# A change to a kernel

A Trainium2 kernel in raw Bass. Each change is traced through the code before it is run; then its result is given, and at the end why.

## The inputs

From the reference program:

~~~python
kernel_name = 'mk_prb_d1_jaxref_r4_40ec00'
~~~

The reference program's inputs, by name, type and shape:

~~~text
L0_attn_x: float32 [4, 512, 512]
L0_attn_wq: float32 [512, 512]
L0_attn_wk: float32 [512, 256]
L0_attn_wv: float32 [512, 256]
L0_attn_wo: float32 [512, 512]
L0_ffn_W_up: float32 [2048, 512]
L0_ffn_W_gate: float32 [2048, 512]
L0_ffn_W_down: float32 [512, 2048]
~~~

## The kernel

This version passes the check below. Parts that the changes do not touch are left out, as marked.

~~~python
import concourse.bass as bass
from concourse import mybir
from contextlib import ExitStack
import numpy as np
F32 = mybir.dt.float32
F16 = mybir.dt.float16
U32 = mybir.dt.uint32
ALU = mybir.AluOpType
ACT = mybir.ActivationFunctionType
AX = mybir.AxisListType
RMAX = bass.bass_isa.ReduceOp.max
RADD = bass.bass_isa.ReduceOp.add
P = 128
B, S, D = 4, 512, 512
H, KV, HD = 16, 8, 32
HA = H + KV
E = 2048
C = D // P
T = S // P
ET = E // P
STK = 3 * HD
ROWS = STK + 2
EPS = 1e-5
X_UP = 11
W_UP = 14
MAX_DOWN = 9
H_DOWN = 4
MAX_GROUPS = H * T // 2
def build(nc, x, wq, wk, wv, wo, w_up_t, w_gate_t, w_down_t, rope_c, rope_s, ident_in, out):
    ctx = ExitStack()
    with ctx:
        def sb(name, shape, dt):
            return ctx.enter_context(nc.sbuf_tensor(name, shape, dt))
        def sem(name):
            return ctx.enter_context(nc.semaphore(name))
        def as16(ap):
            return ap.bitcast(F16)
        x_v = x.rearrange("b (t p) d -> b p t d", p=P)
        out_v = out.rearrange("b (t p) d -> b p t d", p=P)
        t_up = sb("t_up", [P, C, E], F16)
        t_gate = sb("t_gate", [P, C, E], F16)
        w_qkv = sb("w_qkv", [P, 2, C, 1024], F16)
        w_o = sb("w_o", [P, 2, C, D], F16)
        ident = sb("identity", [P, P], F16)
# ... lines 45 to 48 left out
        x_in = sb("x_in", [P, T, D], F32)
        late = sb("late", [P, 8192], F32)
        t_down = as16(late[:, 0:4096]).rearrange("p (e d) -> p e d", e=ET)
        a_tok = as16(late[:, 4096:6144]).rearrange("p (s t d) -> p s t d", s=2, t=T)
        y = late[:, 6144:8192].rearrange("p (t d) -> p t d", t=T)
        hid_raw = sb("hid_raw", [P, 8192], F32)
        hid = as16(hid_raw[:, :]).rearrange("p (s e n) -> p s e n", s=2, e=ET)
# ... lines 56 to 62 stand in the diff
        rope_a = p32[:, 0, 0:HA * HD].rearrange("p (h d) -> p h d", d=HD)
        rope_b = p32[:, 1, 0:HA * HD].rearrange("p (h d) -> p h d", d=HD)
        xs32 = ph[:, 0, :, :].rearrange("p a b -> p (a b)").bitcast(F32).rearrange(
            "p (n d) -> p n d", n=2)
        x_tok = ph[:, 1, :, :].rearrange("p a (s d) -> p (a s) d", s=1).rearrange(
# ... lines 68 to 80 stand in the diff
        rden = sb("rden", [P, T, 1], F32)
        mx = sb("mx", [P, T, H], F32)
        m_tok = sb("m_tok", [P, T, 2, H], F16)
        m_row = sb("m_row", [2 * H, S], F16)
# ... lines 85 to 91 stand in the diff
        theta = sb("theta", [P, 3], F32)
        ntheta = sb("ntheta", [P, 3], F32)
        wmax = sb("wmax", [P, 4], F32)
        wmax_all = sb("wmax_all", [P, 4], F32)
        wpow = sb("wpow", [P, 4], F32)
        winv = sb("winv", [P, 4], F32)
# ... lines 98 to 100 left out
        minus_half = sb("minus_half", [P, T], F32)
        SC, TANH, CD, CA = (coef[:, n:n + 1] for n in (0, 1, 2, 3))
# ... lines 103 to 108 stand in the diff
            absmax_done absmax_all winv_done whi_done wlo_done
            sum_part sum_done sum_all theta_done neg_done up_t gate_t down_t coef_done setup
# ... lines 111 to 118 left out
        (const_in, wq_in, wk_in, wv_in, wo_in, x_in_s, y_in, y_out,
# ... lines 120 to 126 left out
         up_ready, gate_ready, tanh_done, t1_done, h32_ready, hid_done,
         rden_done, e_done, ef_done, attn_done,
# ... lines 129 to 134 stand in the diff
            with eng.Fori(1, H // 2) as i:
                pair(b, i)
        def ge(eng, s, value):
            if not isinstance(value, int) or value > 0:
                eng.wait_ge(s, value)
        @block.sync
        def _(sp):
            sp.dma_start(x_in[:], x_v[0]).then_inc(x_in_s, 16)
            for w, s_in, lo, n in ((wq, wq_in, 0, 512), (wk, wk_in, 512, 256), (wv, wv_in, 768, 256)):
                sp.dma_start(w_raw[:, :, lo:lo + n], w.rearrange("(c p) n -> p c n", p=P)).then_inc(s_in, 16)
# ... lines 145 to 155 stand in the diff
            for c in range(C):
                sp.dma_start(hid_v[:, c * 4:c * 4 + 4, :], down_v[:, c * 4:c * 4 + 4, :]).then_inc(down_in[c], 16)
            def rows_of_maxima(b):
                sp.wait_ge(m_row_s, b + 1)
                for part_ in range(2):
                    sp.dma_start(stk[STK + part_:STK + part_ + 1, 0:H, :],
# ... lines 162 to 172 stand in the diff
                    sp.dma_start(out_v[b - 1, :, t, :], y[:, t, :]).then_inc(y_out, 16)
            sp.wait_ge(y_out, (B - 1) * T * 16)
            sp.dma_start(y, x_v[B - 1]).then_inc(y_in, 16)
# ... lines 176 to 179 left out
        def layernorm_rstd(pool, b=0):
            pool.wait_ge(eps_done, b + 1)
            nc.gpsimd.tensor_tensor(rstd[:, 1, :], rstd[:, 0, :], minus_half[:], ALU.pow).then_inc(pow_done, 1)
        def layernorm_lo(pool, b):
            for t in range(T):
# ... lines 185 to 197 stand in the diff
                                    ALU.mult).then_inc(hid_done, 1)
            pool.wait_ge(hid_done, 2 * n + 1)
            nc.gpsimd.tensor_tensor(hid[:, 1, e, :], h32[:, j, :], hid[:, 0, e, :],
                                    ALU.subtract).then_inc(hid_done, 1)
        def attn_pool(pool, n, j, h):
            pool.wait_ge(ef_done, n + 1)
            nc.gpsimd.tensor_tensor(norm_a[:], norm_e[:, j], norm_f[:, j], ALU.add)
            hi = a_tok[:, 0, :, bass.ts(h, HD)]
            lo = a_tok[:, 1, :, bass.ts(h, HD)]
# ... lines 207 to 209 left out
        def pair_pool(b, i):
            pool = nc.gpsimd
            n = (b * (H // 2) + i) * 2
            if isinstance(i, int) and i == 0:
                ge(pool, aT_ready, b * T)
# ... lines 215 to 220 stand in the diff
            attn_pool(pool, b * H + H - 1, 1, H - 1)
        @block.gpsimd
        def _(pool):
            nc.gpsimd.memset(one[:], 1.0).then_inc(setup, 1)
# ... lines 225 to 242 stand in the diff
                last_head_pool(pool, b)
        def weight_parts():
            return [(w_raw[:, :, lo:lo + n], (w_qkv[:, 0, :, lo:lo + n], w_qkv[:, 1, :, lo:lo + n]))
                    for lo, n in ((0, 512), (512, 256), (768, 256))] + [
                        (wo_raw, (w_o[:, 0], w_o[:, 1]))]
        def attn_t_act(act, b, t):
            act.wait_ge(aT_ready, (b - 1) * T + t + 1)
            if t == 0:
# ... lines 251 to 267 stand in the diff
            hi_part(2)
            xn_out(1)
# ... lines 270 to 281 stand in the diff
                for g in range(3):
                    k = 3 * t + g
                    act.wait_ge(qkT_ready, b * 3 * T + k + 1)
# ... lines 285 to 290 stand in the diff
        def head_act(act, n, j):
            for half in range(2):
                act.wait_ge(sc_ready, 2 * n + half + 1)
                scores = psum[:, 2 * half:2 * half + 2, :]
                ge(act, pl_ready, 2 * n + half - 1)
                nc.scalar.activation(p32[:, half, :], scores, ACT.Exp, scale=SC).then_inc(p32_ready, 1)
                if half == 0:
# ... lines 298 to 306 stand in the diff
            if isinstance(i, int) and isinstance(b, int):
                act.wait_ge(coef_done, 1)
            head_act(act, n, 0)
# ... lines 310 to 322 stand in the diff
        def layernorm_stats(dve, b):
            dve.wait_ge(x_in_s, 16 * (b + 1))
            for t in range(T):
                nc.vector.bn_stats(stats[:, t, :], x_in[:, t, :]).then_inc(mv_done, 1)
            dve.wait_ge(mv_done, b * (2 * T) + T)
            nc.vector.memset(spare[:], 0.0)
            for t in range(T):
# ... lines 330 to 336 stand in the diff
            dve.wait_ge(newton, 3 * b + 1)
            nc.vector.tensor_tensor(c, a, v, ALU.mult).then_inc(newton, 1)
            dve.wait_ge(newton, 3 * b + 2)
            nc.vector.tensor_scalar(f, c, -0.5 * 2.0 ** X_UP, 1.5 * 2.0 ** X_UP, ALU.mult,
# ... lines 341 to 355 stand in the diff
                n = b * T + t
                dve.wait_ge(qkv_ready, n + 1)
# ... lines 358 to 375 left out
                ge(dve, rlo_done, n)
                even, odd = slice(0, HD, 2), slice(1, HD, 2)
# ... lines 378 to 383 stand in the diff
                dve.wait_ge(mx_ready, b * MAX_GROUPS + g + 1)
                nc.vector.tensor_reduce(mx[:, 2 * pair:2 * pair + 2, h],
                                        psum[:, 2 * (g % 2):2 * (g % 2) + 2, :], AX.X,
                                        ALU.max).then_inc(mx_done, 1)
                if g in between:
                    between[g]()
            down = 2.0 ** -MAX_DOWN
            dve.wait_ge(mx_done, (b + 1) * MAX_GROUPS)
            nc.vector.tensor_scalar(m_tok[:, :, 0, :], mx[:], down, None, ALU.mult).then_inc(mh_done, 1)
# ... lines 393 to 408 stand in the diff
            o = psum[:, 6 + j, 0:T * (2 * HD + 1)].rearrange("p (t d) -> p t d", t=T)
            ge(dve, ef_done, n)
            nc.vector.reciprocal(rden[:], o[:, :, 2 * HD:2 * HD + 1]).then_inc(rden_done, 1)
            dve.wait_ge(rden_done, n + 1)
            ge(dve, attn_done, 2 * (n - 1))
            r = rden[:].to_broadcast([P, T, HD])
            nc.vector.tensor_tensor(norm_e[:, j], o[:, :, 0:HD], r, ALU.mult).then_inc(e_done, 1)
# ... lines 416 to 422 stand in the diff
                nc.vector.tensor_tensor(pl[:, j, 2 * half:2 * half + 2, :].rearrange("p a b -> p (a b)"),
# ... lines 424 to 431 stand in the diff
                                           ALU.mult).then_inc(t1_done, 1)
            dve.wait_ge(t1_done, n + 1)
            dve.wait_ge(gate_ready, n + 1)
# ... lines 435 to 482 stand in the diff
                                        ALU.add).then_inc(theta_done, 1)
                dve.wait_ge(theta_done, 2 * n + 1)
                nc.vector.tensor_scalar(theta[:, n:n + 1], scale[:, n:n + 1], 0.5, None, ALU.mult)
# ... lines 486 to 501 stand in the diff
                    nc.vector.tensor_tensor(out_, a, b_, ALU.mult).then_inc(coef_step, 1)
# ... lines 503 to 509 left out
                nc.vector.tensor_scalar(SC, coef[:, 4:5], float(HD) ** -0.5, None, ALU.mult)
# ... lines 511 to 536 stand in the diff
            for t in range(T):
# ... lines 538 to 540 left out
        def pe_front(pe, b):
            first = isinstance(b, int)
            def transpose8(bank, src, inc):
                for k in range(8):
                    m = nc.tensor.transpose(bank16(bank)[:, k * P:(k + 1) * P], src(k), ident[:])
                m.then_inc(inc, 1)
            def x_t(t):
                pe.wait_ge(xl_ready, b * T + t + 1)
                if t >= 2:
# ... lines 550 to 556 stand in the diff
                if t == 0:
# ... lines 558 to 570 left out
            def qk_t(t):
                pe.wait_ge(rlo_done, b * T + t + 1)
                for g in range(3):
# ... lines 574 to 576 left out
                    elif first:
                        pe.wait_ge(xnT_ready, T)
                    else:
# ... lines 580 to 586 stand in the diff
                if g >= 2:
                    pe.wait_ge(mx_done, b * MAX_GROUPS + g - 1)
                for u in range(2):
                    t = 2 * pair + u
                    m = nc.tensor.matmul(psum[:, 2 * (g % 2) + u, :], stk[0:STK, h, t * P:(t + 1) * P],
                                         stk[0:STK, H + h // 2, :], start=True, stop=True)
                m.then_inc(mx_ready, 1)
            if first:
# ... lines 595 to 601 stand in the diff
                qkv(2)
                qk_t(1)
# ... lines 604 to 643 stand in the diff
                                        m_tok[:, t, :, :].rearrange("p s h -> p (s h)"), ident[:])
            m.then_inc(mT_ready, 1)
# ... lines 646 to 676 stand in the diff
                return go
            return [step(k) for k in range(2 * ET)]
        def wo_steps(pe, b, t):
            def step(k):
                def go():
# ... lines 682 to 692 stand in the diff
                return go
            return [step(k) for k in range(3 * C)]
        def pe_pv(pe, n, j, g):
            pe.wait_ge(pl_ready, 2 * n + 2)
            ge(pe, ef_done, n - 1)
            for t in range(T):
                for kt in range(T):
                    for s_, p_part in enumerate((ph, pl)):
                        m = nc.tensor.matmul(psum[:, 6 + j, t * (2 * HD + 1):(t + 1) * (2 * HD + 1)],
# ... lines 702 to 721 stand in the diff
                else:
                    ge(pe, h32_ready, n)
                for c in range(C):
                    for s_ in range(2):
                        m = nc.tensor.matmul(psum[:, bank, :], w[:, c, bass.ts(h, P)], xn_t[:, s_, c, :],
                                             start=c == 0 and s_ == 0, stop=c == C - 1 and s_ == 1)
                m.then_inc(done, 1)
        def pair_pe(b, i):
# ... lines 730 to 759 stand in the diff
def rope_tables():
# ... lines 761 to 785 left out
~~~

## The check

Each version is built for the chip and then run in the instruction-level simulator with its race detector on. The run must end, and the outputs must be finite and agree with the reference within bounds. A version can fail by a data race, a semaphore race, a deadlock, NaN or inf, wrong values, a read of memory that it has not written, or a refusal by the build. The simulator fills memory that was never written with NaN and refuses most reads of bytes that still belong to an earlier tile.

## Change 1, to the kernel above

~~~diff
--- before.py
+++ after.py
@@ -56,7 +56,6 @@
         stk_raw = sb("stk_raw", [P, 6144], F32)
         stk = as16(stk_raw[:, :]).rearrange("p (h n) -> p h n", h=HA)
         w_raw = stk_raw[:, 0:4096].rearrange("p (c n) -> p c n", c=C)
-        wo_raw = stk_raw[:, 4096:6144].rearrange("p (c n) -> p c n", c=C)
         p32 = sb("p32", [P, 2, 2 * S], F32)
         ph = sb("ph", [P, 2, T, S], F16)
         pl = sb("pl", [P, 2, T, S], F16)
@@ -68,13 +67,16 @@
             "p (n s) d -> p n s d", n=2)
         pl_flat = pl[:, :, :, :].rearrange("p a b c -> p (a b c)")
         r32 = pl_flat[:, 0:2 * HA * HD].bitcast(F32).rearrange("p (h d) -> p h d", d=HD)
-        tk = pl_flat[:, 2 * HA * HD:2 * HA * HD + HA * STK].rearrange("p (h d) -> p h d", d=STK)
+        tk = (pl_flat[:, 2 * HA * HD:2 * HA * HD + HA * STK].rearrange("p (h d) -> p h d", d=STK),
+              ph[:, :, :, :].rearrange("p a b c -> p (a b c)")[:, 0:HA * STK].rearrange(
+                  "p (h d) -> p h d", d=STK))
         act_raw = sb("act_raw", [P, 5, D], F32)
         th = act_raw[:, 0:2, :]
         t1 = act_raw[:, 2, :]
         h32 = act_raw[:, 3:5, :]
         a_t = act_raw[:, 0:4, :].rearrange("p a b -> p (a b)").bitcast(F16).rearrange(
             "p (s c n) -> p s c n", s=2, c=C)
+        wo_raw = act_raw[:, 0:4, :]
         norm_e = sb("norm_e", [P, 2, T, HD], F32)
         norm_f = sb("norm_f", [P, 2, T, HD], F32)
         norm_a = sb("norm_a", [P, T, HD], F32)
@@ -85,7 +87,7 @@
         stats = sb("stats", [P, T, 6], F32)
         mv = sb("mv", [P, T, 2], F32)
         rstd = sb("rstd", [P, 6, T], F32)
-        sums = sb("sums", [P, 3, 64], F32)
+        sums = sb("sums", [P, 3, 2 * C], F32)
         part = sb("part", [P, 3], F32)
         total = sb("total", [P, 3], F32)
         scale = sb("scale", [P, 3], F32)
@@ -103,6 +105,7 @@
         WQ, WK, WV, WO = range(4)
         psum = ctx.enter_context(nc.psum_tensor("psum", [P, 8, 512], F32))
         BU, BG = 4, 5
+        DOWN_BANK, WO_BANK = (4, 7, 6, 7), (6, 7, 6, 7)
         def bank16(n):
             return psum[:, n, :].bitcast(F16)
         names = """const_in wq_in wk_in wv_in wo_in x_in_s y_in y_out
@@ -129,6 +132,10 @@
          aT_ready, attnT_ready, down_ready, wo_ready, y1_done, y_ready) = (s[n] for n in names)
         up_in, gate_in, down_in = ([sem(f"{w}_in{c}") for c in range(C)] for w in ("up", "gate", "down"))
         winv_step, coef_step = sem("winv_step"), sem("coef_step")
+        raws = (hid_raw, late, hid_raw)
+        flat = (t_up[:, :, :].rearrange("p c e -> p (c e)"), t_gate[:, :, :].rearrange("p c e -> p (c e)"),
+                as16(late[:, 0:4096]))
+        arrived, turned = (up_in, gate_in, down_in), (up_t, gate_t, down_t)
         block = ctx.enter_context(nc.Block())
         def all_pairs(eng, b, pair):
             pair(b, 0)
@@ -145,11 +152,13 @@
             sp.dma_start(ident[:], ident_in).then_inc(const_in, 16)
             sp.dma_start(cos_t[:], rope_c.rearrange("(t p) d -> p t d", p=P)).then_inc(const_in, 16)
             sp.dma_start(sin_t[:], rope_s.rearrange("(t p) d -> p t d", p=P)).then_inc(const_in, 16)
-            sp.dma_start(wo_raw, wo.rearrange("(c p) n -> p c n", p=P)).then_inc(wo_in, 16)
             for c in range(C):
                 sp.dma_start(hid_raw[:, c * E:(c + 1) * E], w_up_t[c * P:(c + 1) * P, :]).then_inc(up_in[c], 16)
             for c in range(C):
                 sp.dma_start(late[:, c * E:(c + 1) * E], w_gate_t[c * P:(c + 1) * P, :]).then_inc(gate_in[c], 16)
+            sp.dma_start(wo_raw, wo.rearrange("(c p) n -> p c n", p=P)).then_inc(wo_in, 16)
+            sp.wait_ge(xs_ready, T)
+            sp.dma_start(x_in[:], x_v[1]).then_inc(x_in_s, 16)
             sp.wait_ge(up_t, C)
             down_v = w_down_t.rearrange("(e p) d -> p e d", p=P)
             hid_v = hid_raw[:, :].rearrange("p (e d) -> p e d", e=ET)
@@ -162,11 +171,11 @@
                                  m_row[part_ * H:(part_ + 1) * H, :]).then_inc(m_rows, 16)
             rows_of_maxima(0)
             with sp.Fori(1, B) as b:
-                sp.wait_ge(xs_ready, b * T)
-                sp.dma_start(x_in[:], x_v[b]).then_inc(x_in_s, 16)
                 ge(sp, y_out, (b - 1) * T * 16)
                 sp.wait_ge(gate_t, C)
                 sp.dma_start(y, x_v[b - 1]).then_inc(y_in, 16)
+                sp.wait_ge(xs_ready, (b + 1) * T)
+                sp.dma_start(x_in[:], x_v[(b + 1) % B]).then_inc(x_in_s, 16)
                 rows_of_maxima(b)
                 for t in range(T):
                     sp.wait_ge(y_ready, (b - 1) * T + t + 1)
@@ -185,13 +194,15 @@
                 pool.wait_ge(xh_ready, b * T + t + 1)
                 nc.gpsimd.tensor_tensor(x_tok[:, t % 2, 1, :], xs32[:, t % 2, :], x_tok[:, t % 2, 0, :],
                                         ALU.subtract).then_inc(xl_ready, 1)
-        def rope_lo(pool, b):
+        def rope_lo(pool, b, between=lambda t: None):
             for t in range(T):
                 pool.wait_ge(rhi_done, b * T + t + 1)
-                nc.gpsimd.tensor_tensor(tk[:, 0:H, 2 * HD:3 * HD], r32[:, 0:H, :], tk[:, 0:H, HD:2 * HD],
-                                        ALU.subtract)
-                nc.gpsimd.tensor_tensor(tk[:, H:HA, 0:HD], r32[:, H:HA, :], tk[:, H:HA, HD:2 * HD],
-                                        ALU.subtract).then_inc(rlo_done, 1)
+                stack = tk[t % 2]
+                nc.gpsimd.tensor_tensor(stack[:, 0:H, 2 * HD:3 * HD], r32[:, 0:H, :],
+                                        stack[:, 0:H, HD:2 * HD], ALU.subtract)
+                nc.gpsimd.tensor_tensor(stack[:, H:HA, 0:HD], r32[:, H:HA, :],
+                                        stack[:, H:HA, HD:2 * HD], ALU.subtract).then_inc(rlo_done, 1)
+                between(t)
         def hidden_pool(pool, n, j, e):
             pool.wait_ge(h32_ready, n + 1)
             nc.gpsimd.tensor_tensor(hid[:, 0, e, :], h32[:, j, :], one[:].to_broadcast([P, D]),
@@ -215,6 +226,8 @@
             else:
                 attn_pool(pool, n - 1, 1, i * 2 - 1)
             hidden_pool(pool, n, 0, i * 2)
+            if isinstance(i, int):
+                layernorm_rstd(pool, b + 1)
             attn_pool(pool, n, 0, i * 2)
             hidden_pool(pool, n + 1, 1, i * 2 + 1)
         def last_head_pool(pool, b):
@@ -225,18 +238,36 @@
             nc.gpsimd.memset(minus_half[:], -0.5).then_inc(setup, 1)
             nc.gpsimd.memset(v_all[:, :, :, 2 * HD:2 * HD + 1], 1.0).then_inc(setup, 1)
             pool.wait_ge(setup, 3)
-            pool.wait_ge(absmax_done, 4)
-            nc.gpsimd.partition_all_reduce(wmax_all[:], wmax[:], P, RMAX).then_inc(absmax_all, 1)
-            layernorm_rstd(pool)
+            layernorm_rstd(pool, 0)
+            pool.wait_ge(absmax_done, 3)
+            nc.gpsimd.partition_all_reduce(wmax_all[:, 0:3], wmax[:, 0:3], P, RMAX).then_inc(absmax_all, 1)
             layernorm_lo(pool, 0)
-            rope_lo(pool, 0)
-            for n in range(3):
+            pool.wait_ge(wlo_done, 3)
+            pool.wait_ge(xl_ready, T)
+            nc.gpsimd.memset(stk[STK:ROWS, H:HA, :], -float(2 ** MAX_DOWN)).then_inc(setup, 1)
+            pool.wait_ge(setup, 4)
+            def sum_over_all(n):
                 pool.wait_ge(sum_done, n + 1)
                 nc.gpsimd.partition_all_reduce(total[:, n:n + 1], part[:, n:n + 1], P, RADD).then_inc(sum_all, 1)
+            def below(n, c):
+                part_ = slice(c * E, (c + 1) * E)
+                if c == 0:
+                    pool.wait_ge(theta_done, 2 * n + 2)
+                if n == 2:
+                    pool.wait_ge(gate_t, C)
+                nc.gpsimd.tensor_scalar(flat[n][:, part_], raws[n][:, part_], ntheta[:, n:n + 1], None,
+                                        ALU.is_lt).then_inc(neg_done, 1)
+            sum_over_all(0)
+            rope_lo(pool, 0, lambda t: below(0, t))
+            pool.wait_ge(absmax_done, 4)
+            nc.gpsimd.partition_all_reduce(wmax_all[:, 3:4], wmax[:, 3:4], P, RMAX).then_inc(absmax_all, 1)
+            for n in (1, 2):
+                sum_over_all(n)
+                for c in range(C):
+                    below(n, c)
             all_pairs(pool, 0, pair_pool)
             last_head_pool(pool, 0)
             with pool.Fori(1, B) as b:
-                layernorm_rstd(pool, b)
                 layernorm_lo(pool, b)
                 rope_lo(pool, b)
                 all_pairs(pool, b, pair_pool)
@@ -251,17 +282,19 @@
                 act.wait_ge(hid_done, b * 2 * H)
             nc.scalar.copy(a_t[:, :, :, t * P:(t + 1) * P].rearrange("p s c n -> p (s c) n"),
                            bank16(4 + t % 2).rearrange("p (k n) -> p k n", n=P)).then_inc(attnT_ready, 1)
-        def front_act(act, b):
+        def front_act(act, b, sums_too=None):
             first = isinstance(b, int)
             def hi_part(t):
                 act.wait_ge(xs_ready, b * T + t + 1)
                 if t >= 2:
                     act.wait_ge(xT_ready, b * T + t - 1)
+                elif t == 0:
+                    ge(act, pv_done, b * H)
                 nc.scalar.copy(x_tok[:, t % 2, 0, :], xs32[:, t % 2, :]).then_inc(xh_ready, 1)
             def xn_out(t):
                 act.wait_ge(xT_ready, b * T + t + 1)
                 nc.scalar.copy(xn_t[:, :, :, t * P:(t + 1) * P].rearrange("p s c n -> p (s c) n"),
-                               bank16(4 + t % 2).rearrange("p (k n) -> p k n", n=P)).then_inc(xnT_ready, 1)
+                               bank16(5 - t % 2).rearrange("p (k n) -> p k n", n=P)).then_inc(xnT_ready, 1)
             hi_part(0)
             hi_part(1)
             xn_out(0)
@@ -270,12 +303,16 @@
             hi_part(3)
             xn_out(2)
             xn_out(3)
+            for c in range(C):
+                if sums_too:
+                    sums_too(0, c)
             for t in range(T):
                 act.wait_ge(r32_ready, b * T + t + 1)
-                ge(act, qkT_ready, b * 3 * T + 3 * t)
-                nc.scalar.copy(tk[:, :, HD:2 * HD], r32)
-                nc.scalar.copy(tk[:, 0:H, 0:HD], r32[:, 0:H, :])
-                nc.scalar.copy(tk[:, H:HA, 2 * HD:3 * HD], r32[:, H:HA, :]).then_inc(rhi_done, 1)
+                ge(act, qkT_ready, b * 3 * T + 3 * (t - 1))
+                stack = tk[t % 2]
+                nc.scalar.copy(stack[:, :, HD:2 * HD], r32)
+                nc.scalar.copy(stack[:, 0:H, 0:HD], r32[:, 0:H, :])
+                nc.scalar.copy(stack[:, H:HA, 2 * HD:3 * HD], r32[:, H:HA, :]).then_inc(rhi_done, 1)
                 if t == 0 and not first:
                     for u in range(T):
                         attn_t_act(act, b, u)
@@ -285,6 +322,9 @@
                     nc.scalar.copy(stk[0:STK, 8 * g:8 * g + 8, t * P:(t + 1) * P],
                                    bank16(4 + k % 2)[0:STK, :].rearrange("p (h n) -> p h n", n=P)
                                    ).then_inc(stack_done, 1)
+                if sums_too:
+                    sums_too(1, t)
+        def maxima_act(act, b):
             act.wait_ge(mT_ready, b + 1)
             ge(act, m_rows, b * 32)
             nc.scalar.copy(m_row[:], bank16(0)[0:2 * H, 0:S]).then_inc(m_row_s, 1)
@@ -298,9 +338,11 @@
                     ge(act, pv_done, n - 1)
                 nc.scalar.activation(ph[:, j, 2 * half:2 * half + 2, :], scores, ACT.Exp,
                                      scale=SC).then_inc(exp_done, 1)
-            act.wait_ge(up_ready, n + 1)
-            ge(act, t1_done, n - 1)
-            nc.scalar.activation(th[:, j, :], psum[:, BU, :], ACT.Tanh, scale=TANH).then_inc(tanh_done, 1)
+                if half == 0:
+                    act.wait_ge(up_ready, n + 1)
+                    ge(act, t1_done, n - 1)
+                    nc.scalar.activation(th[:, j, :], psum[:, BU, :], ACT.Tanh,
+                                         scale=TANH).then_inc(tanh_done, 1)
         def pair_act(b, i):
             act = nc.scalar
             n = (b * (H // 2) + i) * 2
@@ -310,13 +352,28 @@
             head_act(act, n + 1, 1)
         @block.scalar
         def _(act):
+            def hi_weights(n):
+                src, dst = weight_parts()[n]
+                nc.scalar.activation(dst[0], src, ACT.Copy, scale=winv[:, n:n + 1]).then_inc(whi_done, 1)
+            def absolute_sums(n, c):
+                act.wait_ge(arrived[n][c], 16)
+                for k in (2 * c, 2 * c + 1):
+                    ge(act, sum_part, 2 * C * n + k)
+                    nc.scalar.activation(psum[:, 6:8, :], raws[n][:, k * E // 2:(k + 1) * E // 2], ACT.Abs,
+                                         accum_out=sums[:, n, k:k + 1]).then_inc(sum_part, 1)
             act.wait_ge(winv_done, 1)
-            for n, (src, dst) in enumerate(weight_parts()):
-                nc.scalar.activation(dst[0], src, ACT.Copy, scale=winv[:, n:n + 1]).then_inc(whi_done, 1)
-            front_act(act, 0)
+            for n in range(3):
+                hi_weights(n)
+            front_act(act, 0, absolute_sums)
+            act.wait_ge(winv_done, 2)
+            hi_weights(3)
+            for c in range(C):
+                absolute_sums(2, c)
+            maxima_act(act, 0)
             all_pairs(act, 0, pair_act)
             with act.Fori(1, B) as b:
                 front_act(act, b)
+                maxima_act(act, b)
                 all_pairs(act, b, pair_act)
             for t in range(T):
                 attn_t_act(act, B, t)
@@ -330,7 +387,7 @@
                 nc.vector.bn_aggr(mv[:, t, :], stats[:, t, :]).then_inc(mv_done, 1)
             dve.wait_ge(mv_done, (b + 1) * (2 * T))
             nc.vector.tensor_scalar(rstd[:, 0, :], mv[:, :, 1], EPS, None, ALU.add).then_inc(eps_done, 1)
-        def layernorm_rest(dve, b, before_tile):
+        def layernorm_scale(dve, b):
             dve.wait_ge(pow_done, b + 1)
             v, r, a, c, f = (rstd[:, k, :] for k in range(5))
             nc.vector.tensor_tensor(a, r, r, ALU.mult).then_inc(newton, 1)
@@ -341,15 +398,15 @@
                                     ALU.add).then_inc(newton, 1)
             dve.wait_ge(newton, 3 * b + 3)
             nc.vector.tensor_tensor(rstd[:, 5, :], f, r, ALU.mult).then_inc(rstd_done, 1)
-            dve.wait_ge(rstd_done, b + 1)
-            for t in range(T):
-                if t >= 2:
-                    dve.wait_ge(xl_ready, b * T + t - 1)
-                elif t == 0:
-                    ge(dve, pv_done, b * H)
-                nc.vector.tensor_scalar(xs32[:, t % 2, :], x_in[:, t, :], mv[:, t, 0:1], rstd[:, 5, t:t + 1],
-                                        ALU.subtract, ALU.mult).then_inc(xs_ready, 1)
-        def qk_dve(dve, b):
+        def layernorm_apply(dve, b, t):
+            if t == 0:
+                dve.wait_ge(rstd_done, b + 1)
+                ge(dve, pv_done, b * H - 1)
+            if t >= 2:
+                dve.wait_ge(xl_ready, b * T + t - 1)
+            nc.vector.tensor_scalar(xs32[:, t % 2, :], x_in[:, t, :], mv[:, t, 0:1], rstd[:, 5, t:t + 1],
+                                    ALU.subtract, ALU.mult).then_inc(xs_ready, 1)
+        def qk_dve(dve, b, between=lambda t: None):
             if isinstance(b, int):
                 dve.wait_ge(const_in, 48)
             for t in range(T):
@@ -378,6 +435,7 @@
                 nc.vector.tensor_tensor(r32[:, :, even], rope_a[:, :, even], rope_b[:, :, odd], ALU.add)
                 nc.vector.tensor_tensor(r32[:, :, odd], rope_a[:, :, odd], rope_b[:, :, even],
                                         ALU.add).then_inc(r32_ready, 1)
+                between(t)
         def maxima_dve(dve, b, between):
             for g in range(MAX_GROUPS):
                 h, pair = g // 2, g % 2
@@ -393,16 +451,20 @@
             dve.wait_ge(mh_done, b + 1)
             nc.vector.scalar_tensor_tensor(m_tok[:, :, 1, :], mx[:], down, m_tok[:, :, 0, :], ALU.mult,
                                            ALU.subtract).then_inc(ml_done, 1)
+        def y_after(dve, b):
+            return {5: lambda: y_down(dve, b, 2), 14: lambda: y_down(dve, b, 3),
+                    18: lambda: y_attn(dve, b, 0), 22: lambda: y_attn(dve, b, 1),
+                    28: lambda: y_attn(dve, b, 2), 31: lambda: y_attn(dve, b, 3)}
         def y_down(dve, b, t):
             n = (b - 1) * T + t
             dve.wait_ge(down_ready, n + 1)
-            nc.vector.scalar_tensor_tensor(y[:, t, :], psum[:, 6 + t % 2, :], CD, y[:, t, :], ALU.mult,
+            nc.vector.scalar_tensor_tensor(y[:, t, :], psum[:, DOWN_BANK[t], :], CD, y[:, t, :], ALU.mult,
                                            ALU.add).then_inc(y1_done, 1)
         def y_attn(dve, b, t):
             n = (b - 1) * T + t
             dve.wait_ge(wo_ready, n + 1)
             dve.wait_ge(y1_done, n + 1)
-            nc.vector.scalar_tensor_tensor(y[:, t, :], psum[:, 4 + t % 2, :], CA, y[:, t, :], ALU.mult,
+            nc.vector.scalar_tensor_tensor(y[:, t, :], psum[:, WO_BANK[t], :], CA, y[:, t, :], ALU.mult,
                                            ALU.add).then_inc(y_ready, 1)
         def normalise(dve, n, j):
             dve.wait_ge(pv_done, n + 1)
@@ -416,7 +478,7 @@
             dve.wait_ge(e_done, n + 1)
             nc.vector.tensor_tensor(norm_f[:, j], o[:, :, HD:2 * HD], r, ALU.mult).then_inc(ef_done, 1)
         def head_dve(dve, n, j, first):
-            for half in range(2):
+            def lo_part(half):
                 dve.wait_ge(exp_done, 2 * n + half + 1)
                 if half == 0:
                     ge(dve, pv_done, n - 1)
@@ -424,8 +486,7 @@
                                         p32[:, half, :],
                                         ph[:, j, 2 * half:2 * half + 2, :].rearrange("p a b -> p (a b)"),
                                         ALU.subtract).then_inc(pl_ready, 1)
-            if not first:
-                normalise(dve, n - 1, 1 - j)
+            lo_part(0)
             dve.wait_ge(tanh_done, n + 1)
             ge(dve, h32_ready, n)
             nc.vector.scalar_tensor_tensor(t1, th[:, j, :], 1.0, psum[:, BU, :], ALU.add,
@@ -435,48 +496,47 @@
             ge(dve, hid_done, 2 * (n - 1))
             nc.vector.scalar_tensor_tensor(h32[:, j, :], t1, 2.0 ** -(H_DOWN + 2 * X_UP), psum[:, BG, :],
                                            ALU.mult, ALU.mult).then_inc(h32_ready, 1)
+            lo_part(1)
+            if not first:
+                normalise(dve, n - 1, 1 - j)
         def pair_dve(b, i):
             dve = nc.vector
             n = (b * (H // 2) + i) * 2
             head_dve(dve, n, 0, isinstance(i, int))
+            if isinstance(i, int):
+                layernorm_stats(dve, b + 1)
             head_dve(dve, n + 1, 1, False)
+            if isinstance(i, int):
+                layernorm_scale(dve, b + 1)
         def last_head_dve(dve, b):
             normalise(dve, b * H + H - 1, 1)
         @block.vector
         def _(dve):
-            layernorm_stats(dve, 0)
-            for n, ((src, _), s_in) in enumerate(zip(weight_parts(), (wq_in, wk_in, wv_in, wo_in))):
+            def largest(n, s_in):
                 dve.wait_ge(s_in, 16)
-                nc.vector.tensor_reduce(wmax[:, n:n + 1], src, AX.XY, ALU.max,
+                nc.vector.tensor_reduce(wmax[:, n:n + 1], weight_parts()[n][0], AX.XY, ALU.max,
                                         apply_absolute_value=True).then_inc(absmax_done, 1)
-            dve.wait_ge(absmax_all, 1)
-            nc.vector.tensor_scalar(wmax_all[:], wmax_all[:], 2.0 ** -100, 2.0 ** 100, ALU.max,
-                                    ALU.min).then_inc(winv_step, 1)
-            dve.wait_ge(winv_step, 1)
-            nc.vector.tensor_scalar(wpow[:].bitcast(U32), wmax_all[:].bitcast(U32), 0x7F800000, None,
-                                    ALU.bitwise_and).then_inc(winv_step, 1)
-            dve.wait_ge(winv_step, 2)
-            nc.vector.reciprocal(winv[:], wpow[:]).then_inc(winv_step, 1)
-            dve.wait_ge(winv_step, 3)
-            nc.vector.tensor_scalar(winv[:], winv[:], 2.0 ** W_UP, None, ALU.mult).then_inc(winv_done, 1)
-            dve.wait_ge(winv_done, 1)
-            layernorm_rest(dve, 0, before_tile=None)
-            for n, (src, dst) in enumerate(weight_parts()):
+            def exponents(lo, hi, k):
+                some = slice(lo, hi)
+                dve.wait_ge(absmax_all, k + 1)
+                nc.vector.tensor_scalar(wmax_all[:, some], wmax_all[:, some], 2.0 ** -100, 2.0 ** 100,
+                                        ALU.max, ALU.min).then_inc(winv_step, 1)
+                dve.wait_ge(winv_step, 3 * k + 1)
+                nc.vector.tensor_scalar(wpow[:, some].bitcast(U32), wmax_all[:, some].bitcast(U32),
+                                        0x7F800000, None, ALU.bitwise_and).then_inc(winv_step, 1)
+                dve.wait_ge(winv_step, 3 * k + 2)
+                nc.vector.reciprocal(winv[:, some], wpow[:, some]).then_inc(winv_step, 1)
+                dve.wait_ge(winv_step, 3 * k + 3)
+                nc.vector.tensor_scalar(winv[:, some], winv[:, some], 2.0 ** W_UP, None,
+                                        ALU.mult).then_inc(winv_done, 1)
+                dve.wait_ge(winv_done, k + 1)
+            def lo_weights(n):
+                src, dst = weight_parts()[n]
                 dve.wait_ge(whi_done, n + 1)
                 nc.vector.scalar_tensor_tensor(dst[1], src, winv[:, n:n + 1], dst[0], ALU.mult,
                                                ALU.subtract).then_inc(wlo_done, 1)
-            raws = (hid_raw, late, hid_raw)
-            flat = (t_up[:, :, :].rearrange("p c e -> p (c e)"), t_gate[:, :, :].rearrange("p c e -> p (c e)"),
-                    as16(late[:, 0:4096]))
-            arrived, turned = (up_in, gate_in, down_in), (up_t, gate_t, down_t)
-            def matrix(n):
-                for c in range(C):
-                    dve.wait_ge(arrived[n][c], 16)
-                    nc.vector.tensor_reduce(
-                        sums[:, n, 16 * c:16 * c + 16],
-                        raws[n][:, c * E:(c + 1) * E].rearrange("p (g k) -> p g k", k=P), AX.X, ALU.add,
-                        apply_absolute_value=True).then_inc(sum_part, 1)
-                dve.wait_ge(sum_part, C * (n + 1))
+            def thresholds(n):
+                dve.wait_ge(sum_part, 2 * C * (n + 1))
                 nc.vector.tensor_reduce(part[:, n:n + 1], sums[:, n, :], AX.X, ALU.add).then_inc(sum_done, 1)
                 dve.wait_ge(sum_all, n + 1)
                 nc.vector.tensor_scalar(scale[:, n:n + 1], total[:, n:n + 1], 1.0 / (E * D), 1e-8, ALU.mult,
@@ -486,16 +546,12 @@
                 nc.vector.tensor_scalar(ntheta[:, n:n + 1], scale[:, n:n + 1], -0.5, None,
                                         ALU.mult).then_inc(theta_done, 1)
                 dve.wait_ge(theta_done, 2 * n + 2)
-                if n == 2:
-                    dve.wait_ge(gate_t, C)
-                for c in range(C):
-                    part_ = slice(c * E, (c + 1) * E)
-                    nc.vector.tensor_scalar(flat[n][:, part_], raws[n][:, part_], ntheta[:, n:n + 1], None,
-                                            ALU.is_lt).then_inc(neg_done, 1)
-                    dve.wait_ge(neg_done, C * n + c + 1)
-                    nc.vector.scalar_tensor_tensor(flat[n][:, part_], raws[n][:, part_], theta[:, n:n + 1],
-                                                   flat[n][:, part_], ALU.is_gt,
-                                                   ALU.subtract).then_inc(turned[n], 1)
+            def ternary(n, c):
+                part_ = slice(c * E, (c + 1) * E)
+                dve.wait_ge(neg_done, C * n + c + 1)
+                nc.vector.scalar_tensor_tensor(flat[n][:, part_], raws[n][:, part_], theta[:, n:n + 1],
+                                               flat[n][:, part_], ALU.is_gt,
+                                               ALU.subtract).then_inc(turned[n], 1)
             def coefficients():
                 def step(out_, a, b_):
                     nonlocal k
@@ -511,26 +567,40 @@
                 nc.vector.tensor_scalar(TANH, scale[:, 0:1], 0.5 * 2.0 ** -X_UP, None, ALU.mult)
                 nc.vector.tensor_scalar(CD, coef[:, 7:8], 2.0 ** (H_DOWN - 1), None, ALU.mult)
                 nc.vector.tensor_scalar(CA, coef[:, 5:6], 2.0 ** -W_UP, None, ALU.mult).then_inc(coef_done, 1)
-            dve.wait_ge(wlo_done, 4)
-            nc.vector.memset(stk[STK:ROWS, H:HA, :], -float(2 ** MAX_DOWN)).then_inc(setup, 1)
-            qk_dve(dve, 0)
+            layernorm_stats(dve, 0)
+            for n, s_in in enumerate((wq_in, wk_in, wv_in)):
+                largest(n, s_in)
+            exponents(0, 3, 0)
+            layernorm_scale(dve, 0)
+            layernorm_apply(dve, 0, 0)
+            layernorm_apply(dve, 0, 1)
             for n in range(3):
-                matrix(n)
+                lo_weights(n)
+            layernorm_apply(dve, 0, 2)
+            layernorm_apply(dve, 0, 3)
+            thresholds(0)
+            qk_dve(dve, 0, lambda t: ternary(0, t))
+            largest(3, wo_in)
+            thresholds(1)
+            exponents(3, 4, 1)
+            for c in range(C):
+                ternary(1, c)
+            maxima_dve(dve, 0, {10: lambda: lo_weights(3), 20: lambda: thresholds(2)})
+            for c in range(C):
+                ternary(2, c)
             coefficients()
-            dve.wait_ge(coef_done, 1)
-            maxima_dve(dve, 0, {})
             all_pairs(dve, 0, pair_dve)
             with dve.Fori(1, B) as b:
+                layernorm_apply(dve, b, 0)
+                layernorm_apply(dve, b, 1)
                 last_head_dve(dve, b - 1)
-                layernorm_stats(dve, b)
-                layernorm_rest(dve, b, before_tile=None)
                 dve.wait_ge(y_in, 16 * b)
                 y_down(dve, b, 0)
+                layernorm_apply(dve, b, 2)
+                layernorm_apply(dve, b, 3)
                 qk_dve(dve, b)
                 y_down(dve, b, 1)
-                maxima_dve(dve, b, {8: lambda: y_down(dve, b, 2), 16: lambda: y_down(dve, b, 3),
-                                    20: lambda: y_attn(dve, b, 0), 24: lambda: y_attn(dve, b, 1),
-                                    28: lambda: y_attn(dve, b, 2), 31: lambda: y_attn(dve, b, 3)})
+                maxima_dve(dve, b, y_after(dve, b))
                 all_pairs(dve, b, pair_dve)
             last_head_dve(dve, B - 1)
             dve.wait_ge(y_in, 16 * B)
@@ -550,7 +620,9 @@
                     pe.wait_ge(xnT_ready, b * T + t - 1)
                 elif t == 0:
                     ge(pe, h32_ready, b * H)
-                transpose8(4 + t % 2, lambda k: x_tok[:, t % 2, k // C, (k % C) * P:(k % C + 1) * P],
+                elif not first:
+                    pe.wait_ge(y1_done, (b - 1) * T + 1)
+                transpose8(5 - t % 2, lambda k: x_tok[:, t % 2, k // C, (k % C) * P:(k % C + 1) * P],
                            xT_ready)
             def qkv(t):
                 pe.wait_ge(xnT_ready, b * T + t + 1)
@@ -580,7 +652,7 @@
                         pe.wait_ge(attnT_ready, b * T)
                     for h in range(8):
                         m = nc.tensor.transpose(bank16(4 + k % 2)[0:STK, h * P:(h + 1) * P],
-                                                tk[:, 8 * g + h, :], ident[:])
+                                                tk[t % 2][:, 8 * g + h, :], ident[:])
                     m.then_inc(qkT_ready, 1)
             def maxima(g):
                 h, pair = g // 2, g % 2
@@ -595,7 +667,7 @@
                 pe.wait_ge(const_in, 48)
                 for t in range(T):
                     x_t(t)
-                pe.wait_ge(wlo_done, 4)
+                pe.wait_ge(wlo_done, 3)
                 for t in range(2):
                     qkv(t)
                 qk_t(0)
@@ -604,40 +676,44 @@
                 qkv(3)
                 qk_t(2)
                 qk_t(3)
-                pe.wait_ge(qkv_used, T)
-                pe.wait_ge(stack_done, 3 * T)
-                for g in range(MAX_GROUPS):
-                    maxima(g)
+                tail = []
             else:
-                run_tail(pe, down_steps(pe, b, 0))
-                for t in range(T):
-                    x_t(t)
+                run_tail(pe, down_steps(pe, b, 0)[PE_EARLY:])
+                x_t(0)
+                tail = [f for t in (1, 2, 3) for f in down_steps(pe, b, t)]
+                tail += [f for t in range(T) for f in wo_steps(pe, b, t)]
+                def some(n):
+                    run_tail(pe, tail[:n])
+                    del tail[:n]
+                some(12)
+                x_t(1)
+                some(4)
+                x_t(2)
+                some(4)
+                x_t(3)
+                some(4)
                 qkv(0)
+                attn_t_pe(pe, b, 0)
+                attn_t_pe(pe, b, 1)
                 qkv(1)
-                attn_t_pe(pe, b)
+                attn_t_pe(pe, b, 2)
+                attn_t_pe(pe, b, 3)
                 qk_t(0)
                 qkv(2)
-                run_tail(pe, down_steps(pe, b, 1))
                 qk_t(1)
                 qkv(3)
+                some(8)
                 qk_t(2)
-                tail = []
-                for t in (2, 3):
-                    tail += down_steps(pe, b, t)
-                for t in range(T):
-                    tail += wo_steps(pe, b, t)
-                run_tail(pe, tail[:16])
-                tail = tail[16:]
+                some(20)
                 qk_t(3)
-                run_tail(pe, tail[:8])
-                tail = tail[8:]
-                pe.wait_ge(qkv_used, (b + 1) * T)
-                pe.wait_ge(stack_done, (b + 1) * 3 * T)
-                for g in range(MAX_GROUPS):
-                    maxima(g)
-                    lo = len(tail) * g // MAX_GROUPS
-                    hi = len(tail) * (g + 1) // MAX_GROUPS
-                    run_tail(pe, tail[lo:hi])
+                some(8)
+            pe.wait_ge(qkv_used, (b + 1) * T)
+            pe.wait_ge(stack_done, (b + 1) * 3 * T)
+            for g in range(MAX_GROUPS):
+                maxima(g)
+                lo = len(tail) * g // MAX_GROUPS
+                hi = len(tail) * (g + 1) // MAX_GROUPS
+                run_tail(pe, tail[lo:hi])
             pe.wait_ge(ml_done, b + 1)
             for t in range(T):
                 m = nc.tensor.transpose(bank16(0)[0:2 * H, t * P:(t + 1) * P],
@@ -646,31 +722,34 @@
         def run_tail(pe, steps):
             for step in steps:
                 step()
-        def attn_t_pe(pe, b):
-            pe.wait_ge(attn_done, b * 2 * H)
-            for t in range(T):
-                if t < 2 and isinstance(b, int):
-                    pe.wait_ge(h32_ready, B * H)
-                elif t < 2:
-                    pe.wait_ge(xnT_ready, (b + 1) * T)
-                else:
-                    pe.wait_ge(attnT_ready, (b - 1) * T + t - 1)
-                for k in range(8):
-                    m = nc.tensor.transpose(bank16(4 + t % 2)[:, k * P:(k + 1) * P],
-                                            a_tok[:, k // C, t, (k % C) * P:(k % C + 1) * P], ident[:])
-                m.then_inc(aT_ready, 1)
+        def attn_t_pe(pe, b, t):
+            if t == 0:
+                pe.wait_ge(attn_done, b * 2 * H)
+            if t < 2 and isinstance(b, int):
+                pe.wait_ge(h32_ready, B * H)
+                pe.wait_ge(y1_done, (B - 1) * T + 1)
+            elif t < 2:
+                pe.wait_ge(xnT_ready, (b + 1) * T)
+            else:
+                pe.wait_ge(attnT_ready, (b - 1) * T + t - 1)
+            for k in range(8):
+                m = nc.tensor.transpose(bank16(4 + t % 2)[:, k * P:(k + 1) * P],
+                                        a_tok[:, k // C, t, (k % C) * P:(k % C + 1) * P], ident[:])
+            m.then_inc(aT_ready, 1)
         def down_steps(pe, b, t):
             def step(k):
                 def go():
                     e, s_ = k // 2, k % 2
-                    if k == 0 and t == 0:
+                    if t == 0 and k == 0:
+                        pe.wait_ge(t1_done, b * H)
+                        pe.wait_ge(hid_done, b * 2 * H - 2)
+                    if t == 0 and e == ET - 1 and s_ == 0:
                         pe.wait_ge(hid_done, b * 2 * H)
-                        pe.wait_ge(ef_done, b * H - 1)
-                    if k == 0 and t == 1:
+                    if t in (1, 2) and k == 0:
                         pe.wait_ge(ef_done, b * H)
-                    if k == 0 and t >= 2:
-                        pe.wait_ge(y1_done, (b - 1) * T + t - 1)
-                    m = nc.tensor.matmul(psum[:, 6 + t % 2, :], hid[:, s_, e, t * P:(t + 1) * P],
+                    if t == 3 and k == 0:
+                        pe.wait_ge(y1_done, (b - 1) * T + 2)
+                    m = nc.tensor.matmul(psum[:, DOWN_BANK[t], :], hid[:, s_, e, t * P:(t + 1) * P],
                                          t_down[:, e, :], start=k == 0, stop=k == 2 * ET - 1)
                     if k == 2 * ET - 1:
                         m.then_inc(down_ready, 1)
@@ -682,11 +761,11 @@
                     c, (ap, wp) = k // 3, ((0, 0), (0, 1), (1, 0))[k % 3]
                     if k == 0 and t == 0:
                         pe.wait_ge(attnT_ready, b * T)
-                    if k == 0 and t == 0 and not isinstance(b, int):
-                        pe.wait_ge(stack_done, (b + 1) * 3 * T)
+                    if k == 0 and t < 2:
+                        pe.wait_ge(y1_done, (b - 1) * T + t + 3)
                     if k == 0 and t >= 2:
                         pe.wait_ge(y_ready, (b - 1) * T + t - 1)
-                    m = nc.tensor.matmul(psum[:, 4 + t % 2, :], a_t[:, ap, c, t * P:(t + 1) * P],
+                    m = nc.tensor.matmul(psum[:, WO_BANK[t], :], a_t[:, ap, c, t * P:(t + 1) * P],
                                          w_o[:, wp, c, :], start=k == 0, stop=k == 3 * C - 1)
                     if k == 3 * C - 1:
                         m.then_inc(wo_ready, 1)
@@ -702,20 +781,23 @@
                                              p_part[:, j, kt, t * P:(t + 1) * P], v_all[:, kt, g, :],
                                              start=kt == 0 and s_ == 0, stop=kt == T - 1 and s_ == 1)
             m.then_inc(pv_done, 1)
-        def head_pe(pe, b, n, j, i, previous):
-            h = i * 2 + j
+        PE_EARLY = 8
+        def pe_last(pe, b):
+            run_tail(pe, down_steps(pe, b, 0)[:PE_EARLY])
+            pe_pv(pe, b * H - 1, 1, KV - 1)
+        def scores_pe(pe, b, n, h, i, first):
             for half in range(2):
-                if not previous:
-                    if half == 0:
-                        pe.wait_ge(m_row_s, b + 1)
-                        pe.wait_ge(m_rows, 32 * (b + 1))
-                else:
+                if not first:
                     pe.wait_ge(exp_done, 2 * (n - 1) + half + 1)
+                elif half == 0:
+                    pe.wait_ge(m_row_s, b + 1)
+                    pe.wait_ge(m_rows, 32 * (b + 1))
                 for u in range(2):
                     kt = 2 * half + u
                     m = nc.tensor.matmul(psum[:, kt, :], stk[0:ROWS, H + i, kt * P:(kt + 1) * P],
                                          stk[0:ROWS, h, :], start=True, stop=True)
                 m.then_inc(sc_ready, 1)
+        def up_gate_pe(pe, n, h):
             for w, bank, done in ((t_up, BU, up_ready), (t_gate, BG, gate_ready)):
                 if bank == BU:
                     ge(pe, t1_done, n)
@@ -730,30 +812,37 @@
             pe = nc.tensor
             n = (b * (H // 2) + i) * 2
             start = isinstance(i, int)
-            if start and isinstance(b, int):
-                pe.wait_ge(up_t, C)
-                pe.wait_ge(gate_t, C)
-                pe.wait_ge(setup, 4)
-            if start and not isinstance(b, int):
-                pe.wait_ge(y_ready, b * T)
-            head_pe(pe, b, n, 0, i, not start)
-            if not start:
+            if start:
+                if isinstance(b, int):
+                    pe.wait_ge(up_t, C)
+                    pe.wait_ge(gate_t, C)
+                    pe.wait_ge(setup, 4)
+                up_gate_pe(pe, n, i * 2)
+                scores_pe(pe, b, n, i * 2, i, True)
+            else:
+                scores_pe(pe, b, n, i * 2, i, False)
+                up_gate_pe(pe, n, i * 2)
                 pe_pv(pe, n - 1, 1, i - 1)
-            head_pe(pe, b, n + 1, 1, i, True)
+            scores_pe(pe, b, n + 1, i * 2 + 1, i, False)
+            up_gate_pe(pe, n + 1, i * 2 + 1)
+            if start:
+                ge(pe, y_ready, b * T)
             pe_pv(pe, n, 0, i)
         @block.tensor
         def _(pe):
             pe_front(pe, 0)
             all_pairs(pe, 0, pair_pe)
-            pe_pv(pe, H - 1, 1, KV - 1)
             pe.wait_ge(down_t, C)
+            pe_last(pe, 1)
             with pe.Fori(1, B) as b:
                 pe_front(pe, b)
                 all_pairs(pe, b, pair_pe)
-                pe_pv(pe, b * H + H - 1, 1, KV - 1)
-            run_tail(pe, down_steps(pe, B, 0))
-            attn_t_pe(pe, B)
-            for t in range(1, T):
+                pe_last(pe, b + 1)
+            run_tail(pe, down_steps(pe, B, 0)[PE_EARLY:])
+            run_tail(pe, down_steps(pe, B, 1))
+            for t in range(T):
+                attn_t_pe(pe, B, t)
+            for t in (2, 3):
                 run_tail(pe, down_steps(pe, B, t))
             for t in range(T):
                 run_tail(pe, wo_steps(pe, B, t))
~~~

### Trace

1. Hunks in order.
- Buffers: `wo_raw` moves from `stk_raw[4096:6144]` to `act_raw[:, 0:4]`, over th, t1, half of h32 and a_t. `tk` becomes a pair, the second over `ph`. `sums` becomes [P,3,8]. `DOWN_BANK`, `WO_BANK` are new.
- sync: wo loads after gate; x_in for b+1 is prefetched.
- gpsimd: split absmax, `is_lt` passes, the `stk` memset, early rstd.
- scalar: Abs sums into banks 6 and 7, `xn_out` from bank `5 - t % 2`, Tanh between halves.
- vector: split exponents, `ternary`, moved layernorm, `y_after`.
- tensor: `PE_EARLY`, `some(n)`, new waits.

2. Does the new `tk[1]` fit and stay clear of x_tok? `HA * STK` = 24*96 = 2304 fp16; `ph` holds 2*4*512 = 4096. `xs32` is ph[:,0], elements 0..2047; `x_tok` is ph[:,1], 2048..4095. tk[1] covers both in part. The first write of tk[1] is the Act copy at t=1, after `r32_ready`, which needs `qkv_ready` 2, hence PE past qkv(1), issued after all x_t transposes; Act itself has passed xn_out(3), which waited `xT_ready` 4. Pool's reads of xs32 were complete by `xl_ready` T, which x_t waited for. In the loop PE runs the same order: x_t(3) precedes qkv(0). Later exps write ph after maxima, after `stack_done`, after all transposes. Closed.

3. tk reuse: Act at t waits `qkT_ready` >= 12b+3(t-1). At t=2 this is 3: tk[0] transposes of t=0 done. At t=0 with b≥1 it asks 12b-3, but the previous batch is long done. At t=1 it asks 12b. r32 is rewritten by DVE at t after `ge(dve, rlo_done, n)`; Pool's rlo waits rhi. Closed. tk[0] lies in pl elements 1536..3839; pl was last read by PV of head H-1. In the loop, DVE's qk_dve writes r32 in pl after `last_head_dve`, which waits `pv_done` b*H. Closed.

4. wo_raw in act_raw: DMA writes at start; readers are `largest(3)` on DVE, `hi_weights(3)` on Act, and `lo_weights(3)` on DVE. First other writer: th Tanh in head 0 on Act, after maxima_act(0), which waits `mT_ready`, itself after `ml_done`, after maxima_dve including lo_weights(3) at g=10. The Tanh is ordered behind lo_weights by that chain. Closed.

5. `stk` memset by Pool: stk rows 96..97, heads 16..23, overlap w_raw? stk_raw has 6144 floats; H:HA in fp16 columns 16*512=8192..12287, i.e. floats 4096..6143. w_raw is 0..4095. There is no overlap now. Partition start 96, count 2. The memset waits `wlo_done` 3. Act's `stk[0:96]` writes begin at `stack_done`; heads 0..15 lie in w_raw bytes, read by lo_weights. PE waits wlo_done 3 before qkv, and qk_t follows, so the stack copies are after. Closed. `setup` increments: three memsets plus one = 4, and PE waits 4.

6. Is Pool's `wait_ge(wlo_done, 3)` placed to deadlock? Pool runs layernorm_rstd, absmax, layernorm_lo(0), then waits. layernorm_rstd(0) waits eps_done 1, at the end of layernorm_stats. absmax needs 3 `largest`; ok. layernorm_lo t=0,1 needs xh from Act: Act waits winv_done, three hi_weights, then hi_part. DVE: exponents(0), scale, apply 0, 1, lo_weights 0..2 (need whi 3), apply 2 (xl_ready 1). Act hi_part(2) needs xs_ready 3 and xT_ready 1. PE x_t(0) needs xl 1. Flows. PE x_t(2) needs xnT_ready 1. Flows.

7. Next: DVE thresholds(0) waits `sum_part` 8. Act's sums_too(0,c) for c 0..3 gives 2 increments each: 8, after xn_out(3). Then `sum_done`; Pool sum_over_all(0) after memset. Then theta. DVE qk_dve(0): t=0 needs qkv_ready; PE qkv(0) needs wlo 3, xnT. r32_ready 1; then between ternary(0,0) needs neg_done 1. Pool rope_lo t=0 needs rhi_done 1 from Act, then below(0,0) waits theta_done 2. Act: t=0 copies, then 3 stack copies needing qkT (PE qk_t(0), rlo 1). PE order: qkv(0), qkv(1), qk_t(0), qkv(2)... qkv evacuated by DVE. qkv(2) probably waits qkv_used 1 (left out), met before ternary. sums_too(1,t) gives 2 per t: 8 more, total 16. thresholds(1) waits 16. Closed.

8. Act sum bank clash: Abs writes `psum[:, 6:8]`. Who else uses banks 6 and 7 then? qkv(t) destinations are left out. maxima use 0..3. sums_too(0) run on Act after xn_out(3), before PE's qkv results may be being written. In the passing code qkv outputs 1024 columns, two banks; down_steps(b,1) in banks 6+1=7 ran between qkv(2) and qk_t(1), and y_down(1) after qk_dve, so qkv lay outside 6 and 7 there; transposes are 4 and 5. So qkv is in 0..3. Closed by inference from the printed lines. Abs shape: raws slice is E/2=1024 elements against out [P,2,512]: in [P,1024] 2-D, out 3-D, equal counts. The exp call similarly had p32[:, half, :] 1024 out against scores 2x512, so mixed shapes are accepted. `ge(act, sum_part, 8n+k)` orders the writes. The accumulator writes a column of fp32; legal.

9. Sum with n=2: Act absolute_sums(2,c) needs down_in, whose DMA waits `up_t` 4 by ternary(0,3). hid_raw is read by sums n=0 before, since thresholds(0) precede ternary. Pool's below(0) reads before neg_done. Closed. But Act waits winv_done 2 first: DVE largest(3), thresholds(1), exponents(3,4,1). exponents wait absmax_all 2: Pool after rope_lo and absmax_done 4, in order before sum_over_all(1)! DVE thresholds(1) waits sum_all 2, Pool's sum_over_all(1) follows the wmax reduce, which needs only absmax_done 4, already issued. Fine. Pool below(1,c), then sum_over_all(2) waits sum_done 3: DVE thresholds(2) at g=20, needs sum_part 24 by Act. Act needs hi_weights(3), then sums. Fine. Then below(2,0): theta_done 6 and gate_t 4. gate_t comes from ternary(1) before maxima. Fine. `flat[2]` overwrites late[0:4096], gate raw; closed by gate_t. late[4096:8192] likewise: y DMA waits gate_t; a_tok after.

10. Do Act's sums(2) in 6,7 meet PE? First PV in bank 6 comes after pl_ready of head 0, past maxima_act. Closed by Act's own order and `exp_done`.

11. x_in prefetch: `x_v[1]` waits xs_ready T=4. layernorm_stats(1) waits x_in_s 32, run in pair 0 batch 0. mv is rewritten by bn_aggr after applies of batch 0; rstd same engine, with Pool pow reading rstd[0]. layernorm_stats(b+1) with b a loop register for `i` int; waits mv_done (b+1)*8+4, increments match. layernorm_apply(b) uses mv from previous pairs. At b=3, stats(4) reads x_v[(3+1)%4]=x_v[0]; DMA waits xs_ready 16. sp order: y DMA first, then xs_ready (b+1)*4. x_in_s total 5 loads. The final `sp.dma_start(y, ...)` unaffected. `(b + 1) % B` on a register expression is a new construct; whether the library supports modulo the Trainium skill does not say.
Is x_v[b] loaded before apply(b)'s mv use: yes, stats precede.

12. layernorm_apply t=0 waits `pv_done` b*H-1, writing xs32 = ph[:,0]. The last head H-1 has j=1 using ph[:,1]; so ph[:,0] is free once PV of head H-2 is done. pe_last: PV(H-1) writes bank 7 later. tk[1] not involved. Act hi_part(0) waits pv_done b*H before writing x_tok in ph[:,1]. Closed. Does DVE stall? layernorm_apply(b,1) needs nothing more, then last_head normalise waits pv_done. Fine.

13. PE_EARLY: run before the last PV. Waits `t1_done` bH, for BU bank 4, DOWN_BANK[0]=4. t1_done means DVE has read bank 4 last; Act's Tanh earlier. Wait `hid_done` bH*2-2; steps k 0..7 read e 0..3. t_down: down_t waited before pe_last(1). Remaining k 8..31: e==15 waits hid_done full. Start flag only at k=0; bank 4 unbothered by PV in 6/7. Closed. x_t(0) now writes bank 5 (BG): waits h32_ready bH. Then some(12) of down 1 in bank 7: waits ef_done bH, which DVE does in last_head_dve. x_t(1) in bank 4 waits y1_done (b-1)T+1: DVE y_down(0) after last_head, needs y_in and down_ready. Good. DVE's apply 2 comes after y_down(0), needing xl_ready bT+1. Good. x_t(2) in bank 5 waits xnT_ready bT+1. xn_out(t) reads 5-t%2. matches.

14. tail sequence: down 1 (32), down 2 (32), down 3 (32), wo 4*12=48: total 144. some: 12,4,4,4 = 24, +8 = 32, +20 = 52, +8 = 60. Down 2 at step 32 in bank 6: ef_done. Down 2 finishes at 64; down 3, bank 7, waits y1_done (b-1)T+2, y_down(1), after qk_dve. Remaining 84 over 32 groups: lo=84*g//32. Down 2's last step index 63 (local 3): hi at g=1 is 5, so run after maxima(1). DVE y_down(2) sits in between[5]: needs it; PE issues maxima(g) waiting mx_done g-1. PE by g=6 can pass. Step 64 (local 4), run at g=1, waits y1_done +2: y_down(1) precedes maxima_dve. Down 3 ends local 35: hi at g≥36/84*32=13.7, so g=13 gives 14*84/32=36. DVE y_down(3) at between[14]: fine. wo 0 starts local 36, g=14 after maxima(14): waits y1_done +3 (y_down(2) at 5). Bank 6. Ends local 47, hi 48 at (g+1)=18.3, g=18 gives 49. DVE y_attn(0) at between[18], after tensor_reduce 18. PE: maxima(18) needs mx_done 17; tail through local 48. wo 1 starts local 48 at g=18, waiting y1_done +4, y_down(3) at 14. Fine. wo 1 ends local 59, hi 60 at g+1=22.86, g=22 gives 60. y_attn(1) at 22. Fine. wo 2 starts local 60 at g=23 (hi 63): waits y_ready +1: y_attn(0) at 18. Ends 71: hi 72 at 27.4, g=27 gives 73. y_attn(2) at 28. wo 3 starts 72 at g=27: waits y_ready +2, y_attn(1) at 22. Ends 83, g=31. y_attn(3) at 31. No cycle.

15. attn transposes: PE attn_t_pe(b,0) and (b,1) between qkv(0) and qkv(1). Act evacuates after rhi t=0, which needs r32_ready, from qkv(0). PE attn_t_pe(b,2) waits attnT_ready +1: Act at t=0 after copies, r32_ready bT+1: DVE qk_dve(0). Available since qkv(0) was issued; Act then copies u=0,1. PE wait at t=2 comes after qkv(1). Fine. attn_t t<2 waits xnT_ready (b+1)T, which includes bank 4 and 5 reads. a_t overwrites act_raw 0:4: th, t1, h32[0], Act waits hid_done. Closed. Bank 4 down accumulators are finished. qk_t(0) for bank 4/5 waits attnT_ready bT; Act has done all four before its stack copies.
attn_t_pe waits attn_done 2bH: Pool's last_head_pool runs before layernorm_lo(b). Good.

16. Epilogue: down(B,0) rest, down(B,1) in 7 waiting ef_done; attn_t t=0 in bank 4 waits y1_done +1; t=2 waits attnT. DVE epilogue lines are partly left out: y_in, then y_down and y_attn. If the unchanged DVE tail is y_down 0..3 then y_attn, wo waits +3, +4 and down 3's +2 are met. Act's attn_t_act(B) follows. Does PE's first y_attn bank collide? down 2 (6) precedes wo 0 (6) by y1_done +3. Closed.

17. Pair loop: Tanh now sits within head_act between halves. Act half 0 exp, then up_ready n+1; PE in non-start issues scores (both halves) before up_gate; scores half 1 wait exp_done 2(n-1)+2, previous head's second exp. Fine. Start: up_gate first; up waits t1_done n, gate h32_ready n. In the start case bank 4 and 5 were last read by stack copies (stack_done) : closed, as PE waited that. Batch b head 0: bank 6 PV waits y_ready bT. Is it within reach of DVE? `ge(pe, y_ready, b*T)` after maxima, yes. PV n=0 waits pl_ready 2. DVE: lo_part 0, t1, h32, lo_part 1, then normalise(n-1): PE pe_pv(n-1) comes after up_gate(n), and its own waits on DVE are pl_ready 2n and ef_done n-2. Head n+1 scores wait exp_done of head n; Act half 1 exp waits pl_ready 2n+... `ge(pl_ready, 2n+half-1)`: half 1 asks 2n, previous head done. p32[half] is written while DVE reads of the previous head done. Normalise now follows lo_part(1), and PV(n-1) waits ef_done n-2; met at previous head. Closed. Exp into ph[:,j] half 0 waits pv_done n-1 (heads ≤ n-2). PE's pv(n-2) was issued before. Fine.

18. Pool pair 0: layernorm_rstd(b+1) after hidden(n): waits eps_done b+2; DVE runs stats after head_dve(n). Head_dve(n+1) needs attn_done? normalise(n) waits attn_done 2(n-1). Pool attn_pool(n) is after rstd, no cycle: stats need only x_in_s, whose DMA in sp iteration b waits xs_ready, met by front, before rows_of_maxima. For b≥1 iteration, y_out wait of earlier; fine. `pow` ordering by pow_done; layernorm_scale waits pow_done b+2. newton counts 3b+.. hold.

19. Operand legality: Pool `tensor_scalar` is_lt with fp32 in, fp16 out and [P,1] pointer; SBUF only. `neg_done` ordering with ternary kept. Pool's ntheta read waits theta_done 2n+2. Coefficients: DVE no longer waits coef_done, but Act waits it before first Exp, and y_down uses CD much later; DVE's first CD read is in the loop, after pair chains through Act, though the race detector sees transitive order through exp_done. Closed. `up_t` for n=2 is down_t, waited. Act's hi_weights(3) reads winv[3], waits winv_done 2, and `weight_parts` is a shared function defined before. `PE_EARLY` is defined in the tensor scope after use in nested pe_front, resolved at call time if pe_front is nested in the same enclosing build; the block function runs later. If the decorator runs at once, it is still after the def. Fine.

20. Weighing: the riskiest access is Abs scratch into banks 6 and 7, held by the printed ordering and the old bank-7 use; next is tk[1] over ph, closed by the x_t transposes preceding qkv. Residual risk lies in left-out lines (qkv banks, DVE tail) and `(b + 1) % B`. No fault was found; the forecast is a pass.

Verdict before the run: it passes the check (chance of passing: 70 in 100).

### Result

The version passed the check.

## Why change 1 passed

A near version deadlocked:

~~~text
DeadlockException: Deadlock detected!
simulate(): machine quiescent with 57 timeline(s) still parked — deadlock:
  core 0 I-1152: parked on SemWait { wait: SyncWait { sync_type: semaphore, id: 111, ant_name: Some("whi_done"), wait_mode: sem_ge_imm, wait_value: Some(4), wait_reg: None }, receive_overhead_ns: 7 }
  core 0 I-203: parked on SemWait { wait: SyncWait { sync_type: semaphore, id: 114, ant_name: Some("sum_done"), wait_mode: sem_ge_imm, wait_value: Some(3), wait_reg: None }, receive_overhead_ns: 35 }
[cut]
~~~

From that version to this one:

~~~diff
--- before.py
+++ after.py
@@ -325,4 +325,5 @@
                 if sums_too:
                     sums_too(1, t)
+        def maxima_act(act, b):
             act.wait_ge(mT_ready, b + 1)
             ge(act, m_rows, b * 32)
@@ -369,7 +370,9 @@
             for c in range(C):
                 absolute_sums(2, c)
+            maxima_act(act, 0)
             all_pairs(act, 0, pair_act)
             with act.Fori(1, B) as b:
                 front_act(act, b)
+                maxima_act(act, b)
                 all_pairs(act, b, pair_act)
             for t in range(T):
@@ -450,7 +453,7 @@
                                            ALU.subtract).then_inc(ml_done, 1)
         def y_after(dve, b):
-            return {8: lambda: y_down(dve, b, 2), 14: lambda: y_down(dve, b, 3),
+            return {5: lambda: y_down(dve, b, 2), 14: lambda: y_down(dve, b, 3),
                     18: lambda: y_attn(dve, b, 0), 22: lambda: y_attn(dve, b, 1),
-                    26: lambda: y_attn(dve, b, 2), 30: lambda: y_attn(dve, b, 3)}
+                    28: lambda: y_attn(dve, b, 2), 31: lambda: y_attn(dve, b, 3)}
         def y_down(dve, b, t):
             n = (b - 1) * T + t
@@ -596,6 +599,6 @@
                 layernorm_apply(dve, b, 2)
                 layernorm_apply(dve, b, 3)
+                qk_dve(dve, b)
                 y_down(dve, b, 1)
-                qk_dve(dve, b)
                 maxima_dve(dve, b, y_after(dve, b))
                 all_pairs(dve, b, pair_dve)
~~~

The place that could most easily break is the Act order in batch 0. Act must run `hi_weights(3)` and `absolute_sums(2, c)` before it waits on `mT_ready`. The passing version does: `front_act(act, 0, absolute_sums)` ends with the sums, then come `act.wait_ge(winv_done, 2)`, `hi_weights(3)`, the third sums and only then `maxima_act(act, 0)`.

DVE needs both results inside `maxima_dve`: `lo_weights(3)` at g=10 waits `whi_done` 4, and `thresholds(2)` at g=20 waits `sum_part` 24. Only after group 31 does it give `ml_done`, which PE needs for the transposes that raise `mT_ready`.

In the near version, without the line `def maxima_act(act, b):`, the wait on `mT_ready` stood in `front_act`. Act then stopped before its fourth weight, and the cycle Act, DVE, PE, Act closed. The message fits: I-1152 is parked on `whi_done` 4, which in the printed lines only DVE's `lo_weights(3)` awaits; I-203 on `sum_done` 3, which only Pool's `sum_over_all(2)` awaits, since DVE never reached g=20. Act's and PE's parked lines are cut, but DVE at g=10 has already taken `sum_part` 16 in `thresholds(1)`, so Act was past its second sums, and its next wait in `front_act` was `mT_ready`. The other hunks act only in the loop from b = 1, which DVE never reached. One of them removes a second cycle there: with `y_down(dve, b, 1)` ahead of `qk_dve`, DVE would wait for down 1, which PE ends only after `qk_t(0)`, and that waits `rlo_done`, which needs `qk_dve`.

The rule comes from the code: waits on an engine are met in its program order. Such a cycle would hang a chip too (not run).

The trace in hindsight. Two small slips were found, and neither carries a conclusion. Step 2 says that tk[1] covers `xs32` and `x_tok` "both in part", but its elements 0..2303 cover all of `xs32` (0..2047) and 256 elements of `x_tok`. Step 8 places the first sums "before PE's qkv results may be being written", but no printed wait orders the two: `qkv(0)` waits `wlo_done` 3 and `xnT_ready` 1, not the sums, so only the different banks keep them apart. Steps 4 and 9 come nearest to the cause: step 4 places the Tanh "after maxima_act(0), which waits `mT_ready`", and step 9 says of the third sums "needs hi_weights(3), then sums". Neither follows `whi_done` 4 at g=10 back to Act, and step 20 ranks the Abs scratch as riskiest. The recounts hold: 144 tail steps, 60 issued early, 84 over 32 groups, 5 x_in loads, `sum_part` 24.

Step 8 placed the qkv banks by inference from the printed lines around them, since the qkv lines are left out; bank 7 alone does not settle bank 6. Step 16 rested on the partly hidden DVE tail. For this check, the pass settles those doubts and `(b + 1) % B`.

To carry over. When work is moved into the middle of another engine's loop, as `lo_weights(3)` and `thresholds(2)` are here, check that the engine feeding it issues that work before its own wait on the loop's final result.
